# A change to a kernel

A Trainium2 kernel in Tile for eight cores. Each change is traced through the code before it is run; then its result is given, and at the end why.

## The inputs

From the reference program:

~~~python
kernel_name = 'mk_xattn_seq_d2_seqx_r4_f9a3ee'
~~~

The reference program's inputs, by name, type and shape, before any split over the cores:

~~~text
x: bfloat16 [128, 128, 256]
ctx_1024: bfloat16 [128, 128, 256]
mask_1x1xSxS2_fk1: bfloat16 [1, 1, 128, 128]
mask_Bx1x1xS2_fk0: bfloat16 [128, 1, 1, 128]
L0_xattn_mask: bfloat16 [256, 256]
L0_xattn_wq: bfloat16 [128, 16, 3]
L0_xattn_wk: bfloat16 [128, 16, 3]
L0_xattn_wv: bfloat16 [128, 16, 3]
L0_xattn_gamma: bfloat16 [128]
L0_xattn_beta: bfloat16 [128]
L1_xattn_mha1_wq: bfloat16 [256, 256]
L1_xattn_mha1_bq: bfloat16 [256]
L1_xattn_mha1_wk: bfloat16 [256, 256]
L1_xattn_mha1_bk: bfloat16 [256]
L1_xattn_mha1_wv: bfloat16 [256, 256]
L1_xattn_mha1_bv: bfloat16 [256]
L1_xattn_mha1_wo: bfloat16 [256, 256]
L1_xattn_mha1_bo: bfloat16 [256]
L1_xattn_mha2_wq: bfloat16 [256, 256]
L1_xattn_mha2_bq: bfloat16 [256]
L1_xattn_mha2_wk: bfloat16 [256, 256]
L1_xattn_mha2_bk: bfloat16 [256]
L1_xattn_mha2_wv: bfloat16 [256, 256]
L1_xattn_mha2_bv: bfloat16 [256]
L1_xattn_mha2_wo: bfloat16 [256, 256]
L1_xattn_mha2_bo: bfloat16 [256]
L1_xattn_ffn_w1: bfloat16 [256, 1024]
L1_xattn_ffn_b1: bfloat16 [1024]
L1_xattn_ffn_w2: bfloat16 [1024, 256]
L1_xattn_ffn_b2: bfloat16 [256]
L1_xattn_ln1_g: bfloat16 [256]
L1_xattn_ln1_b: bfloat16 [256]
L1_xattn_ln2_g: bfloat16 [256]
L1_xattn_ln2_b: bfloat16 [256]
L1_xattn_ln3_g: bfloat16 [256]
L1_xattn_ln3_b: bfloat16 [256]
~~~

## The kernel

This version passes the check below.

~~~python
from concourse import mybir
from concourse.masks import make_identity
F32 = mybir.dt.float32
BF = mybir.dt.bfloat16
ACT = mybir.ActivationFunctionType
ALU = mybir.AluOpType
NB = 16
NU = 8
def input_shard_spec():
    ax = ("core_a", "core_b", "hbm")
    return {
        "x": (ax, None, None),
        "ctx_1024": (ax, None, None),
        "mask_Bx1x1xS2_fk0": (ax, None, None, None),
    }
class Pools:
    pass
def setup(tc, ins, P):
    nc = tc.nc
    W = Pools()
    c = P.const
    ident = c.tile([128, 128], BF, name="ident")
    make_identity(nc, ident[:])
    W.ident = ident
    def load(name, shape, ap, eng):
        t = c.tile(shape, BF, name="w_" + name)
        eng.dma_start(out=t[:], in_=ap)
        return t
    wc = {}
    for n, eng in (("wq", nc.sync), ("wk", nc.scalar), ("wv", nc.sync)):
        wc[n] = load("c" + n, [128, 16, 3], ins["L0_xattn_" + n][:, :, :], eng)
    rows = c.tile([28, 128], BF, name="vrows")
    names = ["mha1_bq", "mha1_bk", "mha1_bv", "mha2_bq", "mha2_bk", "mha2_bv",
             "ln1_g", "ln1_b", "ln2_g", "ln2_b"]
    r = 0
    W.col = {}
    for i, n in enumerate(names):
        (nc.sync, nc.scalar)[i % 2].dma_start(
            out=rows[r:r + 2, :], in_=ins["L1_xattn_" + n][:].rearrange("(t p) -> t p", p=128))
        W.col[n] = r
        r += 2
    nc.sync.dma_start(out=rows[r:r + 8, :], in_=ins["L1_xattn_ffn_b1"][:].rearrange("(t p) -> t p", p=128))
    W.col["ffn_b1"] = r
    for k in ("mha1", "mha2"):
        for n in ("wq", "wk", "wv", "wo"):
            setattr(W, k + n, load(k + n, [128, 2, 256], ins["L1_xattn_%s_%s" % (k, n)][:, :].rearrange("(t p) f -> p t f", p=128),
                                   nc.gpsimd if k == "mha2" else nc.scalar))
    W.w1 = load("w1", [128, 2, 1024], ins["L1_xattn_ffn_w1"][:, :].rearrange("(t p) f -> p t f", p=128), nc.gpsimd)
    W.w2 = load("w2", [128, 8, 256], ins["L1_xattn_ffn_w2"][:, :].rearrange("(t p) f -> p t f", p=128), nc.gpsimd)
    W.g0 = load("g0", [128, 128], ins["L0_xattn_gamma"][:].unsqueeze(0).to_broadcast([128, 128]), nc.sync)
    W.b0 = load("b0", [128, 128], ins["L0_xattn_beta"][:].unsqueeze(0).to_broadcast([128, 128]), nc.sync)
    W.g3 = load("g3", [128, 256], ins["L1_xattn_ln3_g"][:].unsqueeze(0).to_broadcast([128, 256]), nc.gpsimd)
    W.b3 = load("b3", [128, 256], ins["L1_xattn_ln3_b"][:].unsqueeze(0).to_broadcast([128, 256]), nc.gpsimd)
    m0 = load("m0", [128, 2, 256], ins["L0_xattn_mask"][:, :].rearrange("(t p) k -> p t k", p=128), nc.sync)
    m2 = load("m2", [16, 128], ins["mask_Bx1x1xS2_fk0"][:, 0, 0, :], nc.sync)
    brow = c.tile([1, 3, 256], BF, name="brow")
    for i, n in enumerate(("mha1_bo", "mha2_bo", "ffn_b2")):
        nc.scalar.dma_start(out=brow[:, i, :], in_=ins["L1_xattn_" + n][:].unsqueeze(0))
    m8 = c.tile([128, 8], F32, name="m8")
    nc.gpsimd.memset(m8[:], 1.0)
    nc.gpsimd.affine_select(out=m8[:], in_=m8[:], pattern=[[-16, 8]], compare_op=ALU.is_ge, fill=0.0, base=0, channel_multiplier=1)
    nc.gpsimd.affine_select(out=m8[:], in_=m8[:], pattern=[[16, 8]], compare_op=ALU.is_ge, fill=0.0, base=15, channel_multiplier=-1)
    meo = c.tile([128, 2], F32, name="meo")
    nc.vector.tensor_reduce(out=meo[:], in_=m8[:].rearrange("p (g e) -> p e g", e=2), axis=mybir.AxisListType.X, op=ALU.add)
    W.me, W.mo = meo[:, 0:1], meo[:, 1:2]
    for n in ("wq", "wk", "wv"):
        wt = c.tile([128, 3, 128], BF, name="ct" + n)
        ps = P.ps.tile([128, 3, 128], BF, name="ps_w", tag="a")
        for t in range(3):
            ex = P.tmp.tile([128, 8, 16], BF, name="ex")
            nc.vector.tensor_tensor(out=ex[:], in0=wc[n][:, :, t].unsqueeze(1).to_broadcast([128, 8, 16]),
                                    in1=m8[:].unsqueeze(2).to_broadcast([128, 8, 16]), op=ALU.mult)
            nc.tensor.transpose(ps[:, t, :], ex[:].rearrange("p g i -> p (g i)"), ident[:])
        nc.vector.tensor_copy(wt[:], ps[:])
        setattr(W, "c" + n, wt)
    ps = P.ps.tile([128, 28], BF, name="ps_v", tag="a")
    nc.tensor.transpose(ps[:], rows[:], ident[0:28, 0:28])
    cols = c.tile([128, 28], F32, name="cols")
    nc.vector.tensor_copy(cols[:], ps[:])
    colsb = c.tile([128, 28], BF, name="colsb")
    nc.vector.tensor_copy(colsb[:], ps[:])
    W.cols = cols
    W.ones2 = c.tile([128, 128], BF, name="ones2")
    nc.vector.memset(W.ones2[:], 0.0)
    nc.vector.memset(W.ones2[0:1, :], 1.0)
    W.brows = c.tile([128, 3, 256], BF, name="brows")
    nc.vector.memset(W.brows[:], 0.0)
    for i, k in enumerate(("mha1", "mha2")):
        ps = P.ps.tile([1, 256], F32, name="ps_b", tag="a")
        cv = W.col[k + "_bv"]
        for t in range(2):
            nc.tensor.matmul(ps[:], colsb[:, cv + t:cv + t + 1], getattr(W, k + "wo")[:, t, :], start=(t == 0), stop=(t == 1))
        nc.vector.tensor_tensor(out=W.brows[0:1, i, :], in0=ps[:], in1=brow[:, i, :], op=ALU.add)
    nc.vector.tensor_copy(W.brows[0:1, 2, :], brow[:, 2, :])
    e0 = c.tile([128, 2, 256], BF, name="e0")
    nc.scalar.activation(e0[:], m0[:], ACT.Exp, scale=-1e9)
    ps = P.ps.tile([128, 2, 128], BF, name="ps_m", tag="a")
    for t in range(2):
        nc.tensor.transpose(ps[:, t, :], e0[:, t, t * 128:(t + 1) * 128], ident[:])
    W.e0d = c.tile([128, 2, 128], BF, name="e0d")
    nc.vector.tensor_copy(W.e0d[:], ps[:])
    e2 = c.tile([16, 128], BF, name="e2")
    nc.scalar.activation(e2[:], m2[:], ACT.Exp, scale=-1e9)
    ps = P.ps.tile([128, 16], BF, name="ps_m2", tag="a")
    nc.tensor.transpose(ps[:], e2[:], ident[0:16, 0:16])
    W.e2c = c.tile([128, 16], F32, name="e2c")
    nc.vector.tensor_copy(W.e2c[:], ps[:])
    W.mrow = c.tile([128, 128], BF, name="mrow")
    W.crow = c.tile([128, 512], BF, name="crow")
    pieces = (-3992977408.0, -7012352.0, -10240.0)
    assert sum(pieces) == -4e9
    m1 = ins["mask_1x1xSxS2_fk1"][0, 0, 0:1, :]
    for g in range(4):
        for i in range(3):
            nc.gpsimd.dma_start(out=W.mrow[32 * g + i:32 * g + i + 1, :], in_=m1)
    nc.vector.memset(W.crow[:], pieces[0])
    nc.gpsimd.affine_select(out=W.crow[:], in_=W.crow[:], pattern=[[0, 512]], compare_op=ALU.is_equal, fill=0.0, base=0, channel_multiplier=0)
    pid3 = c.tile([128, 4], F32, name="pid3")
    nc.gpsimd.iota(pid3[:], pattern=[[-32, 4]], base=0, channel_multiplier=1, allow_small_or_imprecise_dtypes=True)
    sel = c.tile([128, 3, 4], F32, name="sel")
    for i in range(3):
        nc.vector.tensor_scalar(sel[:, i, :], pid3[:], float(i), pieces[i], op0=ALU.is_equal, op1=ALU.mult)
    val = c.tile([128, 1], F32, name="val")
    nc.vector.tensor_reduce(out=val[:], in_=sel[:], axis=mybir.AxisListType.XY, op=ALU.add)
    nc.vector.memset(W.crow[:], 1.0)
    nc.vector.tensor_scalar(W.crow[:], W.crow[:], val[:], None, op0=ALU.mult)
    mb = c.tile([128, 128], BF, name="mb")
    nc.gpsimd.dma_start(out=mb[:], in_=m1.to_broadcast([128, 128]))
    mm = c.tile([128, 1], F32, name="mm")
    nc.vector.tensor_reduce(out=mm[:], in_=mb[:], axis=mybir.AxisListType.X, op=ALU.min)
    W.mmb = c.tile([128, 1], F32, name="mmb")
    nc.vector.tensor_scalar(W.mmb[:], mm[:], 1e9, None, op0=ALU.mult)
    W.mhalf = c.tile([128, 4], F32, name="mhalf")
    nc.vector.memset(W.mhalf[:], -0.5)
    W.va0 = [c.tile([128, 4, 8, 17], BF, name="va0_%d" % i) for i in range(2)]
    W.va1 = [c.tile([128, 2, 16, 17], BF, name="va1_%d" % i) for i in range(2)]
    W.va2 = [c.tile([128, 2, 16, 17], BF, name="va2_%d" % i) for i in range(2)]
    for v in W.va0 + W.va1:
        nc.gpsimd.memset(v[:], 1.0)
    return W
def rstd_of(nc, P, W, mv, n, eps):
    ve = P.st.tile([128, 4], F32, name="ve")
    nc.gpsimd.tensor_scalar(ve[:, 0:n], mv[:, 0:n, 1], eps, None, op0=ALU.add)
    rs = P.st.tile([128, 4], F32, name="rs")
    nc.gpsimd.tensor_tensor(out=rs[:, 0:n], in0=ve[:, 0:n], in1=W.mhalf[:, 0:n], op=ALU.pow)
    return rs
def layer0(tc, P, W, u, ins):
    nc = tc.nc
    xp = P.io.tile([128, 2, 258], BF, name="xp")
    cp = P.io.tile([128, 2, 258], BF, name="cp")
    for t, src in ((xp, "x"), (cp, "ctx_1024")):
        nc.sync.dma_start(out=t[:, :, 1:257], in_=ins[src][2 * u:2 * u + 2, :, :].rearrange("b c l -> c b l"))
        nc.gpsimd.tensor_copy(t[:, :, 0:258:257], t[:, :, 2:256:253])
    psq = P.ps.tile([128, 2, 256], F32, name="psq", tag="a")
    for t in range(3):
        nc.tensor.matmul(psq[:], W.cwq[:, t, :], xp[:, :, t:t + 256], start=(t == 0), stop=(t == 2))
    qf = P.w.tile([128, 2, 256], BF, name="qf0")
    nc.scalar.copy(qf[:], psq[:])
    qe = P.w.tile([128, 2, 256], BF, name="qe0")
    qo = P.w.tile([128, 2, 256], BF, name="qo0")
    nc.vector.tensor_scalar(qe[:], qf[:], W.me, None, op0=ALU.mult)
    nc.vector.tensor_scalar(qo[:], qf[:], W.mo, None, op0=ALU.mult)
    psk = P.ps.tile([128, 2, 256], F32, name="psk", tag="a")
    for t in range(3):
        nc.tensor.matmul(psk[:], W.cwk[:, t, :], cp[:, :, t:t + 256], start=(t == 0), stop=(t == 2))
    kf = P.w.tile([128, 2, 256], BF, name="kf0")
    nc.vector.tensor_copy(kf[:], psk[:])
    psv = P.ps.tile([128, 4, 128], F32, name="psv", tag="a")
    for b in range(2):
        for kt in range(2):
            for t in range(3):
                nc.tensor.matmul(psv[:, b * 2 + kt, :], cp[:, b, kt * 128 + t:kt * 128 + t + 128], W.cwv[:, t, :], start=(t == 0), stop=(t == 2))
    va = W.va0[u % 2]
    nc.scalar.copy(va[:, :, :, 0:16], psv[:].rearrange("p k (h d) -> p k h d", d=16))
    pt0, pt1 = {}, {}
    sc = float(8.0 ** -0.5)
    def scores0(b, half):
        s = P.ps2.tile([128, 2, 512], F32, name="s2", tag="s")
        for e, q in ((0, qe), (1, qo)):
            for gi in range(2):
                r = 32 * (2 * half + gi)
                nc.tensor.matmul(s[:, gi, e * 256:(e + 1) * 256], kf[r:r + 32, b, 0:128], q[r:r + 32, b, :], start=True, stop=True)
        p = P.pt.tile([128, 2, 2, 256], BF, name="pt0")
        nc.scalar.activation(p[:].rearrange("p g e q -> p g (e q)"), s[:], ACT.Exp, scale=sc)
        nc.gpsimd.tensor_tensor(out=p[:, :, :, 0:128], in0=p[:, :, :, 0:128],
                                in1=W.e0d[:, 0, :].unsqueeze(1).unsqueeze(1).to_broadcast([128, 2, 2, 128]), op=ALU.mult)
        pt0[b, half] = p
    def scores1(half):
        s = P.ps2.tile([128, 2, 512], F32, name="s2", tag="s")
        for b in range(2):
            for e, q in ((0, qe), (1, qo)):
                for gi in range(2):
                    r = 32 * (2 * half + gi)
                    o = (b * 2 + e) * 128
                    nc.tensor.matmul(s[:, gi, o:o + 128], kf[r:r + 32, b, 128:256], q[r:r + 32, b, 128:256], start=True, stop=True)
        p = P.pt.tile([128, 2, 4, 128], BF, name="pt1")
        nc.scalar.activation(p[:].rearrange("p g e q -> p g (e q)"), s[:], ACT.Exp, scale=sc)
        nc.gpsimd.tensor_tensor(out=p[:].rearrange("p g e q -> p (g e) q"), in0=p[:].rearrange("p g e q -> p (g e) q"),
                                in1=W.e0d[:, 1, :].unsqueeze(1).to_broadcast([128, 8, 128]), op=ALU.mult)
        pt1[half] = p
    scores0(0, 0)
    scores0(0, 1)
    scores1(0)
    scores1(1)
    scores0(1, 0)
    scores0(1, 1)
    psx = P.ps.tile([128, 4, 128], BF, name="psx", tag="a")
    for b in range(2):
        for qt in range(2):
            nc.tensor.transpose(psx[:, b * 2 + qt, :], xp[:, b, 1 + qt * 128:129 + qt * 128], W.ident[:])
    xT = P.w.tile([128, 4, 128], BF, name="xT")
    nc.vector.tensor_copy(xT[:], psx[:])
    xr = P.w.tile([128, 4, 128], F32, name="xr")
    mv = P.st.tile([128, 4, 2], F32, name="mv")
    bs = P.st.tile([128, 4, 6], F32, name="bs")
    for b in range(2):
        po = P.ps.tile([128, 2, 8, 17], F32, name="po", tag="a")
        for qt in range(2):
            for h in range(8):
                g, e = h // 2, h % 2
                half, gi = g // 2, g % 2
                p0 = pt0[b, half]
                nc.tensor.matmul(po[:, qt, h, :], p0[:, gi, e, qt * 128:(qt + 1) * 128], va[:, b * 2, h, :], start=True, stop=(qt == 0))
                if qt == 1:
                    nc.tensor.matmul(po[:, qt, h, :], pt1[half][:, gi, b * 2 + e, :], va[:, b * 2 + 1, h, :], start=False, stop=True)
        rc = P.rc[:, 48 * u + 16 * b: 48 * u + 16 * b + 16]
        nc.vector.reciprocal(rc, po[:, :, :, 16].rearrange("p t h -> p (t h)"))
        on = P.w.tile([128, 16, 16], F32, name="on0")
        nc.vector.tensor_tensor(out=on[:], in0=po[:, :, :, 0:16].rearrange("p t h d -> p (t h) d"), in1=rc.unsqueeze(2).to_broadcast([128, 16, 16]), op=ALU.mult)
        nc.vector.tensor_tensor(out=xr[:, 2 * b:2 * b + 2, :], in0=on[:].rearrange("p (t h) d -> p t (h d)", t=2), in1=xT[:, 2 * b:2 * b + 2, :], op=ALU.add)
        for qt in range(2):
            nc.vector.bn_stats(out=bs[:, 2 * b + qt, :], in_=xr[:, 2 * b + qt, :])
            nc.vector.bn_aggr(out=mv[:, 2 * b + qt, :], in_=bs[:, 2 * b + qt, :])
    rs = rstd_of(nc, P, W, mv, 4, 1e-5)
    z = P.w.tile([128, 4, 128], BF, name="z0")
    for i in range(4):
        nc.vector.tensor_scalar(z[:, i, :], xr[:, i, :], mv[:, i, 0:1], rs[:, i:i + 1], op0=ALU.subtract, op1=ALU.mult)
    x1 = P.w.tile([128, 4, 128], BF, name="x1")
    nc.gpsimd.tensor_tensor(out=x1[:], in0=z[:], in1=W.g0[:].unsqueeze(1).to_broadcast([128, 4, 128]), op=ALU.mult)
    nc.gpsimd.tensor_tensor(out=x1[:], in0=x1[:], in1=W.b0[:].unsqueeze(1).to_broadcast([128, 4, 128]), op=ALU.add)
    psc = P.ps.tile([128, 4, 128], BF, name="psc", tag="a")
    for b in range(2):
        for t in range(2):
            nc.tensor.transpose(psc[:, b * 2 + t, :], cp[:, b, 1 + t * 128:129 + t * 128], W.ident[:])
    cT = P.w.tile([128, 4, 128], BF, name="cT")
    nc.vector.tensor_copy(cT[:], psc[:])
    return x1, cT
def mha(tc, P, W, u, k, xq, xkv):
    nc = tc.nc
    first = k == "mha1"
    wq, wk, wv, wo = (getattr(W, k + n) for n in ("wq", "wk", "wv", "wo"))
    xq4 = xq[:].rearrange("p (b t) c -> p b t c", b=2)
    xk4 = xkv[:].rearrange("p (b t) c -> p b t c", b=2)
    def proj(w, x4, bias, name):
        ps = P.ps.tile([128, 2, 2, 128], F32, name="psp", tag="a")
        for t in range(2):
            for dt in range(2):
                nc.tensor.matmul(ps[:, t, :, :], w[:, dt, t * 128:(t + 1) * 128], x4[:, :, dt, :], start=(dt == 0), stop=(dt == 1))
        o = P.w.tile([128, 2, 2, 128], BF, name=name + k)
        cb = W.col[k + bias]
        nc.vector.tensor_tensor(out=o[:].rearrange("p t b c -> p t (b c)"), in0=ps[:].rearrange("p t b c -> p t (b c)"),
                                in1=W.cols[:, cb:cb + 2].unsqueeze(2).to_broadcast([128, 2, 256]), op=ALU.add)
        return o
    kf = proj(wk, xk4, "_bk", "kf")
    psv = P.ps.tile([128, 2, 256], F32, name="psv1", tag="a")
    for b in range(2):
        for dt in range(2):
            nc.tensor.matmul(psv[:, b, :], xk4[:, b, dt, :], wv[:, dt, :], start=(dt == 0), stop=(dt == 1))
    if first:
        va = W.va1[u % 2]
        nc.scalar.copy(va[:, :, :, 0:16], psv[:].rearrange("p b (h d) -> p b h d", d=16))
    else:
        va = W.va2[u % 2]
        for b in range(2):
            ec = W.e2c[:, 2 * u + b:2 * u + b + 1]
            nc.vector.tensor_scalar(va[:, b, :, 0:16], psv[:, b, :].rearrange("p (h d) -> p h d", d=16), ec, None, op0=ALU.mult)
            nc.gpsimd.tensor_copy(va[:, b, :, 16], ec.to_broadcast([128, 16]))
    qf = proj(wq, xq4, "_bq", "qf")
    qe = P.w.tile([128, 2, 2, 128], BF, name="qe" + k)
    qo = P.w.tile([128, 2, 2, 128], BF, name="qo" + k)
    nc.vector.tensor_scalar(qe[:], qf[:], W.me, None, op0=ALU.mult)
    nc.vector.tensor_scalar(qo[:], qf[:], W.mo, None, op0=ALU.mult)
    psT = P.ps.tile([128, 4, 128], BF, name="psT", tag="a")
    for b in range(2):
        pts = []
        for half in range(2):
            s = P.ps2.tile([128, 2, 512], F32, name="s2", tag="s")
            if first:
                for gi in range(2):
                    r = 32 * (2 * half + gi)
                    nc.tensor.matmul(s[:, gi, :], W.mrow[r:r + 3, :], W.crow[r:r + 3, :], start=True, stop=False)
            for t in range(2):
                for e, q in ((0, qe), (1, qo)):
                    for gi in range(2):
                        r = 32 * (2 * half + gi)
                        o = (t * 2 + e) * 128
                        nc.tensor.matmul(s[:, gi, o:o + 128], kf[r:r + 32, t, b, :], q[r:r + 32, t, b, :], start=not first, stop=(not first or (t == 1 and e == 1)))
            p = P.pt.tile([128, 2, 4, 128], BF, name="ptm")
            if first:
                nc.scalar.activation(p[:].rearrange("p g e q -> p g (e q)"), s[:], ACT.Exp, scale=0.25, bias=W.mmb[:])
            else:
                nc.scalar.activation(p[:].rearrange("p g e q -> p g (e q)"), s[:], ACT.Exp, scale=0.25)
            pts.append(p)
        po = P.ps.tile([128, 16, 17], F32, name="po1", tag="a")
        for h in range(16):
            t, g, e = h // 8, (h % 8) // 2, h % 2
            nc.tensor.matmul(po[:, h, :], pts[g // 2][:, g % 2, t * 2 + e, :], va[:, b, h, :], start=True, stop=True)
        o = 48 * u + 32 + 0
        base = (0 if first else 1) * 2 + b
        rc = P.rc2[:, 64 * u + 16 * base: 64 * u + 16 * base + 16]
        nc.vector.reciprocal(rc, po[:, :, 16])
        at = P.w.tile([128, 16, 16], BF, name="at" + k)
        nc.vector.tensor_tensor(out=at[:], in0=po[:, :, 0:16], in1=rc.unsqueeze(2).to_broadcast([128, 16, 16]), op=ALU.mult)
        for t in range(2):
            nc.tensor.transpose(psT[:, b * 2 + t, :], at[:, 8 * t:8 * t + 8, :].rearrange("p h d -> p (h d)"), W.ident[:])
    aT = P.w.tile([128, 4, 128], BF, name="aT" + k)
    nc.vector.tensor_copy(aT[:], psT[:])
    i = 0 if first else 1
    psy = P.ps.tile([128, 2, 256], F32, name="psy", tag="a")
    for b in range(2):
        nc.tensor.matmul(psy[:, b, :], W.ones2[:], W.brows[:, i, :], start=True, stop=False)
        for t in range(2):
            nc.tensor.matmul(psy[:, b, t * 128:(t + 1) * 128], xq[:, b * 2 + t, :], W.ident[:], start=False, stop=False)
        for t in range(2):
            nc.tensor.matmul(psy[:, b, :], aT[:, b * 2 + t, :], wo[:, t, :], start=False, stop=(t == 1))
    return norm_T(tc, P, W, psy, "ln1" if first else "ln2")
def norm(tc, P, W, psy, name):
    nc = tc.nc
    bs = P.st.tile([128, 4, 6], F32, name="bs")
    mv = P.st.tile([128, 4, 2], F32, name="mv")
    for b in range(2):
        nc.vector.bn_stats(out=bs[:, b, :], in_=psy[:, b, :])
        nc.vector.bn_aggr(out=mv[:, b, :], in_=bs[:, b, :])
    rs = rstd_of(nc, P, W, mv, 2, 1e-6)
    z = P.w.tile([128, 2, 256], BF, name="z" + name)
    for b in range(2):
        nc.vector.tensor_scalar(z[:, b, :], psy[:, b, :], mv[:, b, 0:1], rs[:, b:b + 1], op0=ALU.subtract, op1=ALU.mult)
    return z
def norm_T(tc, P, W, psy, name):
    nc = tc.nc
    z = norm(tc, P, W, psy, name)
    psz = P.ps.tile([128, 2, 2, 128], BF, name="psz", tag="a")
    for b in range(2):
        for t in range(2):
            nc.tensor.transpose(psz[:, b, t, :], z[:, b, t * 128:(t + 1) * 128], W.ident[:])
    o = P.w.tile([128, 4, 128], BF, name="o" + name)
    o4 = o[:].rearrange("p (b t) c -> p b t c", b=2)
    cg, cb = W.col[name + "_g"], W.col[name + "_b"]
    for t in range(2):
        nc.vector.tensor_scalar(o4[:, :, t, :], psz[:, :, t, :], W.cols[:, cg + t:cg + t + 1], W.cols[:, cb + t:cb + t + 1], op0=ALU.mult, op1=ALU.add)
    return o
def ffn(tc, P, W, u, x2):
    nc = tc.nc
    x4 = x2[:].rearrange("p (b t) c -> p b t c", b=2)
    hT = P.w.tile([128, 8, 2, 128], BF, name="hT")
    cb = W.col["ffn_b1"]
    for mp in range(4):
        ps = P.ps.tile([128, 2, 2, 128], F32, name="psh", tag="a")
        for i in range(2):
            m = 2 * mp + i
            for dt in range(2):
                nc.tensor.matmul(ps[:, i, :, :], W.w1[:, dt, m * 128:(m + 1) * 128], x4[:, :, dt, :], start=(dt == 0), stop=(dt == 1))
        for i in range(2):
            m = 2 * mp + i
            if i == 0:
                nc.scalar.activation(hT[:, m, :, :], ps[:, i, :, :], ACT.Relu, bias=W.cols[:, cb + m:cb + m + 1])
            else:
                nc.vector.tensor_scalar(hT[:, m, :, :], ps[:, i, :, :], W.cols[:, cb + m:cb + m + 1], 0.0, op0=ALU.add, op1=ALU.max)
    psy = P.ps.tile([128, 2, 256], F32, name="psy", tag="a")
    for b in range(2):
        nc.tensor.matmul(psy[:, b, :], W.ones2[:], W.brows[:, 2, :], start=True, stop=False)
        for t in range(2):
            nc.tensor.matmul(psy[:, b, t * 128:(t + 1) * 128], x2[:, b * 2 + t, :], W.ident[:], start=False, stop=False)
        for m in range(8):
            nc.tensor.matmul(psy[:, b, :], hT[:, m, b, :], W.w2[:, m, :], start=False, stop=(m == 7))
    z = norm(tc, P, W, psy, "ln3")
    o = P.w.tile([128, 2, 256], BF, name="ofin")
    nc.gpsimd.tensor_tensor(out=o[:], in0=z[:], in1=W.g3[:].unsqueeze(1).to_broadcast([128, 2, 256]), op=ALU.mult)
    nc.gpsimd.tensor_tensor(out=o[:], in0=o[:], in1=W.b3[:].unsqueeze(1).to_broadcast([128, 2, 256]), op=ALU.add)
    return o
def send(tc, P, u, o, out):
    nc = tc.nc
    every = P.ev.tile([128, 8, 2, 256], BF, name="every%d" % u)
    with tc.collective(replica_groups=[list(range(8))], shared_outs=[every[:]], sems=1) as cc:
        (recv,) = cc.sems
        inc = cc.remote_dma_broadcast_einops(every[:].rearrange("p r b l -> p r (b l)"), o[:].rearrange("p b l -> p (b l)"), remote_sem=recv, repeat="R p f -> S p R f")
        cc.wait_inc(recv, inc, acquire=[every[:]])
    dst = out[:, :, :].rearrange("(r n) c l -> n c r l", r=8)
    for b in range(2):
        nc.sync.dma_start(out=dst[2 * u + b], in_=every[:, :, b, :])
def kernel(tc, ins, outs):
    nc = tc.nc
    P = Pools()
    with (
        tc.sbuf_pool(name="const", bufs=1) as P.const,
        tc.sbuf_pool(name="tmp", bufs=2) as P.tmp,
        tc.sbuf_pool(name="io", bufs=3) as P.io,
        tc.sbuf_pool(name="w", bufs=2) as P.w,
        tc.sbuf_pool(name="st", bufs=8) as P.st,
        tc.sbuf_pool(name="pt", bufs=4) as P.pt,
        tc.sbuf_pool(name="ev", bufs=1) as P.ev,
        tc.psum_pool(name="ps", bufs=4) as P.ps,
        tc.psum_pool(name="ps2", bufs=2) as P.ps2,
    ):
        P.rc = P.const.tile([128, 48 * NU], F32, name="rcs")
        P.rc2 = P.const.tile([128, 64 * NU], F32, name="rcs2")
        W = setup(tc, ins, P)
        for u in range(NU):
            x1, cT = layer0(tc, P, W, u, ins)
            o1 = mha(tc, P, W, u, "mha1", x1, x1)
            o2 = mha(tc, P, W, u, "mha2", o1, cT)
            o = ffn(tc, P, W, u, o2)
            send(tc, P, u, o, outs[0])
~~~

## The check

Each version is built for the chip and then run in the instruction-level simulator with its race detector on. The run must end, and the outputs must be finite and agree with the reference within bounds. A version can fail by a data race, a semaphore race, a deadlock, NaN or inf, wrong values, a read of memory that it has not written, or a refusal by the build. The simulator fills memory that was never written with NaN and refuses most reads of bytes that still belong to an earlier tile. Tile gives a tile its slot at its first write; tiles of one tag take their slots in the order in which the code first writes them, while other ready work may be reordered; a deadlock over slots is found when the kernel is built.

## Change 1, to the kernel above

~~~diff
--- before.py
+++ after.py
@@ -130,8 +130,10 @@
     nc.vector.tensor_reduce(out=mm[:], in_=mb[:], axis=mybir.AxisListType.X, op=ALU.min)
     W.mmb = c.tile([128, 1], F32, name="mmb")
     nc.vector.tensor_scalar(W.mmb[:], mm[:], 1e9, None, op0=ALU.mult)
-    W.mhalf = c.tile([128, 4], F32, name="mhalf")
-    nc.vector.memset(W.mhalf[:], -0.5)
+    W.eps = {}
+    for e in (1e-5, 1e-6):
+        W.eps[e] = c.tile([128, 1], F32, name="eps%d" % len(W.eps))
+        nc.vector.memset(W.eps[e][:], e)
     W.va0 = [c.tile([128, 4, 8, 17], BF, name="va0_%d" % i) for i in range(2)]
     W.va1 = [c.tile([128, 2, 16, 17], BF, name="va1_%d" % i) for i in range(2)]
     W.va2 = [c.tile([128, 2, 16, 17], BF, name="va2_%d" % i) for i in range(2)]
@@ -139,10 +141,10 @@
         nc.gpsimd.memset(v[:], 1.0)
     return W
 def rstd_of(nc, P, W, mv, n, eps):
-    ve = P.st.tile([128, 4], F32, name="ve")
-    nc.gpsimd.tensor_scalar(ve[:, 0:n], mv[:, 0:n, 1], eps, None, op0=ALU.add)
+    ln = P.st.tile([128, 4], F32, name="ln")
+    nc.scalar.activation(ln[:, 0:n], mv[:, 0:n, 1], ACT.Ln, bias=W.eps[eps][:])
     rs = P.st.tile([128, 4], F32, name="rs")
-    nc.gpsimd.tensor_tensor(out=rs[:, 0:n], in0=ve[:, 0:n], in1=W.mhalf[:, 0:n], op=ALU.pow)
+    nc.scalar.activation(rs[:, 0:n], ln[:, 0:n], ACT.Exp, scale=-0.5)
     return rs
 def layer0(tc, P, W, u, ins):
     nc = tc.nc
@@ -160,11 +162,13 @@
     qo = P.w.tile([128, 2, 256], BF, name="qo0")
     nc.vector.tensor_scalar(qe[:], qf[:], W.me, None, op0=ALU.mult)
     nc.vector.tensor_scalar(qo[:], qf[:], W.mo, None, op0=ALU.mult)
+    yield
     psk = P.ps.tile([128, 2, 256], F32, name="psk", tag="a")
     for t in range(3):
         nc.tensor.matmul(psk[:], W.cwk[:, t, :], cp[:, :, t:t + 256], start=(t == 0), stop=(t == 2))
     kf = P.w.tile([128, 2, 256], BF, name="kf0")
     nc.vector.tensor_copy(kf[:], psk[:])
+    yield
     psv = P.ps.tile([128, 4, 128], F32, name="psv", tag="a")
     for b in range(2):
         for kt in range(2):
@@ -172,6 +176,7 @@
                 nc.tensor.matmul(psv[:, b * 2 + kt, :], cp[:, b, kt * 128 + t:kt * 128 + t + 128], W.cwv[:, t, :], start=(t == 0), stop=(t == 2))
     va = W.va0[u % 2]
     nc.scalar.copy(va[:, :, :, 0:16], psv[:].rearrange("p k (h d) -> p k h d", d=16))
+    yield
     pt0, pt1 = {}, {}
     sc = float(8.0 ** -0.5)
     def scores0(b, half):
@@ -199,11 +204,17 @@
                                 in1=W.e0d[:, 1, :].unsqueeze(1).to_broadcast([128, 8, 128]), op=ALU.mult)
         pt1[half] = p
     scores0(0, 0)
+    yield
     scores0(0, 1)
+    yield
     scores1(0)
+    yield
     scores1(1)
+    yield
     scores0(1, 0)
+    yield
     scores0(1, 1)
+    yield
     psx = P.ps.tile([128, 4, 128], BF, name="psx", tag="a")
     for b in range(2):
         for qt in range(2):
@@ -231,6 +242,7 @@
         for qt in range(2):
             nc.vector.bn_stats(out=bs[:, 2 * b + qt, :], in_=xr[:, 2 * b + qt, :])
             nc.vector.bn_aggr(out=mv[:, 2 * b + qt, :], in_=bs[:, 2 * b + qt, :])
+        yield
     rs = rstd_of(nc, P, W, mv, 4, 1e-5)
     z = P.w.tile([128, 4, 128], BF, name="z0")
     for i in range(4):
@@ -238,6 +250,7 @@
     x1 = P.w.tile([128, 4, 128], BF, name="x1")
     nc.gpsimd.tensor_tensor(out=x1[:], in0=z[:], in1=W.g0[:].unsqueeze(1).to_broadcast([128, 4, 128]), op=ALU.mult)
     nc.gpsimd.tensor_tensor(out=x1[:], in0=x1[:], in1=W.b0[:].unsqueeze(1).to_broadcast([128, 4, 128]), op=ALU.add)
+    yield
     psc = P.ps.tile([128, 4, 128], BF, name="psc", tag="a")
     for b in range(2):
         for t in range(2):
@@ -262,6 +275,7 @@
                                 in1=W.cols[:, cb:cb + 2].unsqueeze(2).to_broadcast([128, 2, 256]), op=ALU.add)
         return o
     kf = proj(wk, xk4, "_bk", "kf")
+    yield
     psv = P.ps.tile([128, 2, 256], F32, name="psv1", tag="a")
     for b in range(2):
         for dt in range(2):
@@ -275,12 +289,14 @@
             ec = W.e2c[:, 2 * u + b:2 * u + b + 1]
             nc.vector.tensor_scalar(va[:, b, :, 0:16], psv[:, b, :].rearrange("p (h d) -> p h d", d=16), ec, None, op0=ALU.mult)
             nc.gpsimd.tensor_copy(va[:, b, :, 16], ec.to_broadcast([128, 16]))
+    yield
     qf = proj(wq, xq4, "_bq", "qf")
     qe = P.w.tile([128, 2, 2, 128], BF, name="qe" + k)
     qo = P.w.tile([128, 2, 2, 128], BF, name="qo" + k)
     nc.vector.tensor_scalar(qe[:], qf[:], W.me, None, op0=ALU.mult)
     nc.vector.tensor_scalar(qo[:], qf[:], W.mo, None, op0=ALU.mult)
-    psT = P.ps.tile([128, 4, 128], BF, name="psT", tag="a")
+    yield
+    ats = []
     for b in range(2):
         pts = []
         for half in range(2):
@@ -301,6 +317,7 @@
             else:
                 nc.scalar.activation(p[:].rearrange("p g e q -> p g (e q)"), s[:], ACT.Exp, scale=0.25)
             pts.append(p)
+            yield
         po = P.ps.tile([128, 16, 17], F32, name="po1", tag="a")
         for h in range(16):
             t, g, e = h // 8, (h % 8) // 2, h % 2
@@ -311,10 +328,15 @@
         nc.vector.reciprocal(rc, po[:, :, 16])
         at = P.w.tile([128, 16, 16], BF, name="at" + k)
         nc.vector.tensor_tensor(out=at[:], in0=po[:, :, 0:16], in1=rc.unsqueeze(2).to_broadcast([128, 16, 16]), op=ALU.mult)
-        for t in range(2):
-            nc.tensor.transpose(psT[:, b * 2 + t, :], at[:, 8 * t:8 * t + 8, :].rearrange("p h d -> p (h d)"), W.ident[:])
+        ats.append(at)
+        yield
+    psT = P.ps.tile([128, 4, 128], BF, name="psT", tag="a")
+    for b in range(2):
+        for t in range(2):
+            nc.tensor.transpose(psT[:, b * 2 + t, :], ats[b][:, 8 * t:8 * t + 8, :].rearrange("p h d -> p (h d)"), W.ident[:])
     aT = P.w.tile([128, 4, 128], BF, name="aT" + k)
     nc.vector.tensor_copy(aT[:], psT[:])
+    yield
     i = 0 if first else 1
     psy = P.ps.tile([128, 2, 256], F32, name="psy", tag="a")
     for b in range(2):
@@ -323,7 +345,7 @@
             nc.tensor.matmul(psy[:, b, t * 128:(t + 1) * 128], xq[:, b * 2 + t, :], W.ident[:], start=False, stop=False)
         for t in range(2):
             nc.tensor.matmul(psy[:, b, :], aT[:, b * 2 + t, :], wo[:, t, :], start=False, stop=(t == 1))
-    return norm_T(tc, P, W, psy, "ln1" if first else "ln2")
+    return (yield from norm_T(tc, P, W, psy, "ln1" if first else "ln2"))
 def norm(tc, P, W, psy, name):
     nc = tc.nc
     bs = P.st.tile([128, 4, 6], F32, name="bs")
@@ -331,6 +353,7 @@
     for b in range(2):
         nc.vector.bn_stats(out=bs[:, b, :], in_=psy[:, b, :])
         nc.vector.bn_aggr(out=mv[:, b, :], in_=bs[:, b, :])
+    yield
     rs = rstd_of(nc, P, W, mv, 2, 1e-6)
     z = P.w.tile([128, 2, 256], BF, name="z" + name)
     for b in range(2):
@@ -338,7 +361,8 @@
     return z
 def norm_T(tc, P, W, psy, name):
     nc = tc.nc
-    z = norm(tc, P, W, psy, name)
+    z = yield from norm(tc, P, W, psy, name)
+    yield
     psz = P.ps.tile([128, 2, 2, 128], BF, name="psz", tag="a")
     for b in range(2):
         for t in range(2):
@@ -366,6 +390,7 @@
                 nc.scalar.activation(hT[:, m, :, :], ps[:, i, :, :], ACT.Relu, bias=W.cols[:, cb + m:cb + m + 1])
             else:
                 nc.vector.tensor_scalar(hT[:, m, :, :], ps[:, i, :, :], W.cols[:, cb + m:cb + m + 1], 0.0, op0=ALU.add, op1=ALU.max)
+        yield
     psy = P.ps.tile([128, 2, 256], F32, name="psy", tag="a")
     for b in range(2):
         nc.tensor.matmul(psy[:, b, :], W.ones2[:], W.brows[:, 2, :], start=True, stop=False)
@@ -373,7 +398,8 @@
             nc.tensor.matmul(psy[:, b, t * 128:(t + 1) * 128], x2[:, b * 2 + t, :], W.ident[:], start=False, stop=False)
         for m in range(8):
             nc.tensor.matmul(psy[:, b, :], hT[:, m, b, :], W.w2[:, m, :], start=False, stop=(m == 7))
-    z = norm(tc, P, W, psy, "ln3")
+    z = yield from norm(tc, P, W, psy, "ln3")
+    yield
     o = P.w.tile([128, 2, 256], BF, name="ofin")
     nc.gpsimd.tensor_tensor(out=o[:], in0=z[:], in1=W.g3[:].unsqueeze(1).to_broadcast([128, 2, 256]), op=ALU.mult)
     nc.gpsimd.tensor_tensor(out=o[:], in0=o[:], in1=W.b3[:].unsqueeze(1).to_broadcast([128, 2, 256]), op=ALU.add)
@@ -388,16 +414,26 @@
     dst = out[:, :, :].rearrange("(r n) c l -> n c r l", r=8)
     for b in range(2):
         nc.sync.dma_start(out=dst[2 * u + b], in_=every[:, :, b, :])
+def unit(tc, P, W, u, ins, out):
+    x1, cT = yield from layer0(tc, P, W, u, ins)
+    yield
+    o1 = yield from mha(tc, P, W, u, "mha1", x1, x1)
+    yield
+    o2 = yield from mha(tc, P, W, u, "mha2", o1, cT)
+    yield
+    o = yield from ffn(tc, P, W, u, o2)
+    yield
+    send(tc, P, u, o, out)
 def kernel(tc, ins, outs):
     nc = tc.nc
     P = Pools()
     with (
         tc.sbuf_pool(name="const", bufs=1) as P.const,
         tc.sbuf_pool(name="tmp", bufs=2) as P.tmp,
-        tc.sbuf_pool(name="io", bufs=3) as P.io,
-        tc.sbuf_pool(name="w", bufs=2) as P.w,
-        tc.sbuf_pool(name="st", bufs=8) as P.st,
-        tc.sbuf_pool(name="pt", bufs=4) as P.pt,
+        tc.sbuf_pool(name="io", bufs=4) as P.io,
+        tc.sbuf_pool(name="w", bufs=3) as P.w,
+        tc.sbuf_pool(name="st", bufs=12) as P.st,
+        tc.sbuf_pool(name="pt", bufs=6) as P.pt,
         tc.sbuf_pool(name="ev", bufs=1) as P.ev,
         tc.psum_pool(name="ps", bufs=4) as P.ps,
         tc.psum_pool(name="ps2", bufs=2) as P.ps2,
@@ -405,9 +441,16 @@
         P.rc = P.const.tile([128, 48 * NU], F32, name="rcs")
         P.rc2 = P.const.tile([128, 64 * NU], F32, name="rcs2")
         W = setup(tc, ins, P)
-        for u in range(NU):
-            x1, cT = layer0(tc, P, W, u, ins)
-            o1 = mha(tc, P, W, u, "mha1", x1, x1)
-            o2 = mha(tc, P, W, u, "mha2", o1, cT)
-            o = ffn(tc, P, W, u, o2)
-            send(tc, P, u, o, outs[0])
+        gens = [unit(tc, P, W, u, ins, outs[0]) for u in range(NU)]
+        lag = 14
+        step = 0
+        live = []
+        while gens or live:
+            if gens and step % lag == 0:
+                live.append(gens.pop(0))
+            for g in list(live):
+                try:
+                    next(g)
+                except StopIteration:
+                    live.remove(g)
+            step += 1
~~~

### Trace

1. The diff, hunk by hunk.
 - Setup: `mhalf` (16 B) goes; two const tiles `eps0` and `eps1`, [128,1] F32, come, kept in the dict `W.eps`.
 - `rstd_of`: the two GpSimd ops become two ScalarE activations, Ln then Exp; st tag `ve` becomes `ln`.
 - `layer0`: yields are inserted; no shape changes.
 - `mha`: yields; `ats` keeps both `at` tiles; `psT` (PSUM tag `a`) is allocated after the loop over b.
 - `norm`, `norm_T`, `ffn`: yields, with `yield from`; `psy` now lives across a yield.
 - `unit` and the driver: up to four units are interleaved, lag 14.
 - Pools: io 3 to 4, w 2 to 3, st 8 to 12, pt 4 to 6.

2. `W.eps` lookup. The keys are 1e-5 and 1e-6. The callers pass `1e-5` from `layer0` and `1e-6` from `norm`, the same literals. Both tiles have one writer, `nc.vector.memset(W.eps[e][:], e)`, placed before any `rstd_of`. Their names differ, so a bufs=1 pool gives each its own slot.

3. Are the new ScalarE operands legal? `nc.scalar.activation(ln[:, 0:n], mv[:, 0:n, 1], ACT.Ln, bias=W.eps[eps][:])` reads fp32 SBUF with an element step of 2 and a per-partition [128,1] bias. The Trainium skill, "ScalarE: Activation LUTs", gives `func(scale * in + bias)` with pointer biases, so this is a legal form. With n=4 all four rows of `mv` were written by `bn_aggr`; with n=2 rows 0 and 1 were. exp(-0.5·ln(var+eps)) is the reciprocal square root; var+eps is positive, so Ln gives neither inf nor NaN.

4. Segments of a unit. `layer0` has 12 yields, and the yield after it in `unit` makes 13. Each `mha` has kf, psv, q, six in the b loop, aT, and two in the norms, which is 12, plus 1 in `unit`. `ffn` has 4+2, plus 1 in `unit`. That is 13+13+13+7 = 46 yields, 47 segments. Unit u starts at step 14u. At step 0 only u=0 runs; at step 42 units 0 to 3 run segments 43, 29, 15 and 1; unit 7 starts at step 98 and ends in step 144.

5. Can PSUM tag `a` (4 slots) deadlock? Only `psy` crosses a yield, since `norm` reads it with `bn_stats` before the yield and with `tensor_scalar` after it.
 - mha1: `psy` is in segment 24 and z in 25. Between them unit u+1 in segment 10 takes psx and one `po`, and unit u-1 in segment 39 takes `psz`. That is three tiles plus `psy`, four slots.
 - mha2, segment 37: u+1 in segment 23 takes `psT`, and u+2 in segment 9 takes none. In the next step u is the oldest live unit.
 - ffn, segment 44: u+2 in segment 16 takes `psp`, u+3 in segment 2 takes `psk`.
 
 No first write must wait for a `psy` whose reader comes later. `psT` is now written and evacuated inside segment 23. Tag `s` is consumed within each segment. The banks are 4 + 2·2 = 8, as before.

6. Do SBUF lifetimes outrun the slots? `cT` is written in segment 13 and last read in 28; the next unit's comes 14 steps later, so two live against three slots. `x1` lives from 12 to 24, `oln1` from 26 to 37. `at` has two live per unit (19 and 22, both read in 23); the next unit's first comes 14 steps after 19. `pt0` is written in 4, 5, 8 and 9, and read in 10 and 11: four of six. `ptm` holds at most two per block, and two units' blocks give four of six. `W.va0[u % 2]` is rewritten by u+2, 28 steps later, after its reads in 10 and 11. By count, no cycle appears.

7. Does the enlarged SBUF fit? The growth is not small: `bufs=3` for w, `bufs=6` for pt, `bufs=4` for io. Bytes per partition, one slot per tag, tags being the names:
 - w: qf0, qe0, qo0, kf0 at 1024 each = 4096; xT 1024; xr (F32) 2048; on0, z0, x1, cT = 4096. Running 11264.
 - w, mha names in two copies: kf, qf, qe, qo, aT = 10·1024 = 10240; at = 2·512 = 1024. Running 22528.
 - w, rest: zln1 to zln3 3072; oln1 and oln2 2048; hT 4096; ofin 1024. Total 32768.
 - At `bufs=3` w needs 98304 (65536 before).
 - pt: pt0, pt1, ptm at 2048 each = 6144; six slots give 36864 (24576 before).
 - io: xp and cp at 1032; four slots give 8256 (6192 before).
 - ev: `name="every%d" % u` makes eight tags of 8·2·256·2 = 8192, so 65536.
 - st: 160 per set (bs 96, mv 32, ln 16, rs 16), twelve sets: 1920.
 - tmp: 512.

8. const, in bytes: the eight mha weights 8192; w1 and w2 8192; va0, va1, va2 6·1088 = 6528; rcs and rcs2 3584; brow and brows 3072; ct tiles 2304; g0, b0, g3, b3 1536; m0, e0, crow 3072; e0d 512; ident, vrows, m2, ones2, e2, mrow, mb 7·256 = 1792; cwq, cwk, cwv 288; small columns about 360. Sum about 39430.

9. The total is 98304 + 36864 + 8256 + 65536 + 1920 + 512 + 39430 = about 250800 bytes, about 245 KiB. The Trainium skill, "SBUF — State Buffer", gives 224 KiB active per partition on trn2 and about 208 KiB usable after the descriptor scratch, which is 212992 bytes. The excess is near 37 KiB, and even 229376 is passed by about 21 KiB.

10. Does the same count explain the version that passes? It gives 65536 + 24576 + 6192 + 65536 + about 1300 + 512 + about 39430 = about 203100, under 212992 by nearly 10 KiB. So counting one slot set per name agrees with it. Could const tiles be shared once setup is done? Its names are distinct, with bufs=1, and the weights, which stay live throughout, could not share one slot. Even leaving out every setup-only tile, the weights, va and rc tiles, over 26000 bytes, on top of w, pt, io and ev (208960) exceed 212992.

11. Weighing: the activation math, the eps tiles, PSUM slots and tile lifetimes all close. The SBUF pools do not fit, whatever the schedule, and this is met when the build places them, before any simulation. The forecast is that the build refuses the kernel for lack of SBUF space.

Verdict before the run: the build refuses it (chance of passing: 5 in 100).

### Result

The version was refused by the build.

~~~text
ValueError: Not enough space for pool "ev" with 64 kb per partition, max_allocated=0 in MemoryType.SB. There was 26.125 kb per partition left
Pool allocated at kernel.py:496
~~~

## Trying a fix

Steps 7 to 9 found this overrun. The message's pool "ev" wants 64 kb, the eight `every%d` tiles, and 26.125 kb is left, so 37.875 kb is missing. The change's `bufs=3` for w costs 32 kb and `bufs=6` for pt 12 kb; neither alone covers it, both together do.

~~~diff
--- before.py
+++ after.py
@@ -432,7 +432,7 @@
         tc.sbuf_pool(name="tmp", bufs=2) as P.tmp,
         tc.sbuf_pool(name="io", bufs=4) as P.io,
-        tc.sbuf_pool(name="w", bufs=3) as P.w,
+        tc.sbuf_pool(name="w", bufs=2) as P.w,
         tc.sbuf_pool(name="st", bufs=12) as P.st,
-        tc.sbuf_pool(name="pt", bufs=6) as P.pt,
+        tc.sbuf_pool(name="pt", bufs=4) as P.pt,
         tc.sbuf_pool(name="ev", bufs=1) as P.ev,
         tc.psum_pool(name="ps", bufs=4) as P.ps,
~~~

The space left becomes 26.125 + 32 + 12 = 70.125 kb, against 64 for ev. The risk is slots. With two, `cT` (segments 13 to 28) meets its third tile 28 steps after the first, and both `at` tiles are read in 23, before the next unit's. The four `pt0` tiles are read by segment 11, and `ptm` has at most three live. Only `psy` crosses a yield in PSUM. A race hidden behind the refusal remains possible but looks unlikely. Chance of passing: 87 in 100.

The patched version passed the check.

The run confirms that the pools fit and that two `w` and four `pt` slots per tag build without a deadlock; the patched version was not run on a chip. The patch cures the fault. It gives up the third `w` slot and the fifth and sixth `pt` slots, and keeps the interleaving. By the count, `bufs=5` for `pt` would leave 0.125 kb, but no run tested that.

## Why change 1 failed

What decides the case is that every tag of a pool holds `bufs` slots at once, for as long as the pool is open, so one more slot in `w` or `pt` is paid for by all its names. The rule follows from Tile's handling of tags, and the budget from the Trainium skill, "SBUF — State Buffer". Before the change, `bufs=2` for `w` and `bufs=4` for `pt` left room for the last SBUF pool.

On a chip. The build refuses this version, so no program exists and nothing reaches a chip.

The trace in hindsight. The forecast before change 1 was right, and steps 7 to 9 decided it. Their excess of about 36.9 KiB lies about 1 KiB below the shortfall in the message; the sums left out padding of small tiles, which likely makes the difference. The space left agrees with a count in which every const name keeps its own slot, as step 10 argues. Step 6 counts four `ptm` tiles for two units; in code order, with the older unit first in each step, at most three are live. The patched version keeps the Ln/Exp operands, the yields and the PSUM tags and passed, which agrees with steps 3 and 5.

To carry over. When a change raises `bufs` on several SBUF pools, add all pools open at the same time in bytes against about 208 KiB usable on trn2, and count a tile that has no `tag=` and whose name varies with a loop index once for each name. Where the sum is over, count in code order how many tiles of each tag are live, and lower `bufs` where that count allows it.
